# A change to a kernel

A Trainium2 kernel in raw Bass. Each change is traced through the code before it is run; then its result is given, and at the end why.

## The inputs

From the reference program:

~~~python
kernel_name = 'mk_adj_preln_d4_adj_r2_1e66c8'
~~~

The reference program's inputs, by name, type and shape:

~~~text
x: float32 [128, 64, 256]
adj: bool [128, 64, 64]
L0_gnn_Wq: float32 [256, 256]
L0_gnn_bq: float32 [256]
L0_gnn_Wk: float32 [256, 256]
L0_gnn_bk: float32 [256]
L0_gnn_Wv: float32 [256, 256]
L0_gnn_bv: float32 [256]
L0_gnn_Wo: float32 [256, 256]
L0_gnn_bo: float32 [256]
L1_gnn_Wq: float32 [256, 256]
L1_gnn_Wk: float32 [256, 256]
L1_gnn_Wv: float32 [256, 256]
L1_gnn_Wo: float32 [256, 256]
L1_gnn_bo: float32 [256]
L2_gnn_W: float32 [4, 256, 256]
L2_gnn_bW: float32 [4, 256]
L2_gnn_attn: float32 [4, 256, 256]
L2_gnn_A_w: float32 [256, 1024]
L2_gnn_fc_w: float32 [256, 256]
L2_gnn_g1_w: float32 [256, 256]
L2_gnn_g2_w: float32 [256, 256]
L2_gnn_gbias: float32 [256]
L3_gnn_map_w: float32 [256, 256]
L3_gnn_map_b: float32 [256]
L3_gnn_q_w: float32 [256, 256]
L3_gnn_q_b: float32 [256]
L3_gnn_k_w: float32 [256, 256]
L3_gnn_k_b: float32 [256]
L3_gnn_gcn_map_w: float32 [256, 256]
L3_gnn_gcn_map_b: float32 [256]
L3_gnn_gcn_W: float32 [32, 32]
~~~

## The kernel

This version passes the check below. Parts that the changes do not touch are left out, as marked.

~~~python
from contextlib import ExitStack
import math
import numpy as np
import concourse.bass as bass
from concourse import mybir
ALU = mybir.AluOpType
ACT = mybir.ActivationFunctionType
AX = mybir.AxisListType
F32 = mybir.dt.float32
F32R = mybir.dt.float32r
BF16 = mybir.dt.bfloat16
U8 = mybir.dt.uint8
P = 128
S = 64
D = 256
KC = D // P
PAIRS = 2
TOK = PAIRS * P
# ... lines 19 to 24 left out
BASE = 160
ROWS = BASE % LINE
HELD_BY_ROWS = (BASE + 64) % LINE
# ... lines 28 to 34 stand in the diff
        return ctx.enter_context(nc.sbuf_tensor(name, shape, dtype))
    pad = at // mybir.dt.size(dtype)
    flat = ctx.enter_context(nc.sbuf_tensor(name, [shape[0], pad + n], dtype, align_bytes=LINE))[:, pad:pad + n]
# ... lines 38 to 43 left out
        self.sem, self.per_group, self.base = sem, per_group, 0
# ... lines 45 to 47 left out
class Group:
    def __init__(self, reg, c):
        self.reg, self.c, self.slot = reg, c, c % 2
    def back(self, k):
        return Group(self.reg, self.c - k)
    def times(self, n):
        return self.c * n if self.reg is None else self.reg * (2 * n) + self.c * n
    def exists(self, groups):
        return self.reg is not None or 0 <= self.c < groups
def after(eng, signal, g, k=None, apart=None):
    k = signal.per_group if k is None else k
    c = g.c
    if g.reg is None and c >= signal.count:
        c, k = signal.count - 1, signal.per_group
    const = signal.base + signal.per_group * c + k
    if g.reg is not None:
        eng.wait_ge(signal.sem, g.reg * (2 * signal.per_group) + const)
        if apart is not None:
            eng.sem_inc(apart.waits_passed.sem, 1)
    elif c >= 0:
        eng.wait_ge(signal.sem, const)
def known(eng, signal, g, k=None, apart=None):
    if g.reg is None:
        after(eng, signal, g, k, apart)
def after_dma(eng, signals, g, apart=None):
    signal = signals[g.slot]
    const = signal.base + 8 * (g.c - g.slot) + 16
    if g.reg is None:
        if const > 0:
            eng.wait_ge(signal.sem, const)
    else:
        eng.wait_ge(signal.sem, g.reg * 16 + const)
        if apart is not None:
            eng.sem_inc(apart.waits_passed.sem, 1)
def run_steps(eng, step, groups, lag, ahead=0):
    head = (lag + 3) // 2 * 2
    body = (groups - head - ahead) // 2 * 2
    for s in range(head):
        step(Group(None, s))
    with eng.Fori(head // 2, (head + body) // 2) as i:
        step(Group(i, 0))
        step(Group(i, 1))
    for s in range(head + body, groups + lag):
        step(Group(None, s))
class Core:
    def __init__(self, nc, ctx, groups):
        self.nc, self.ctx, self.groups = nc, ctx, groups
# ... lines 95 to 97 left out
        self.ps = ctx.enter_context(nc.psum_tensor("banks", [P, 8, BANK], F32))
        self.x_res = tile(ctx, nc, "x_res", [P, 2, PAIRS, D], F32)
        self.y = tile(ctx, nc, "y", [P, 2, PAIRS, D], F32)
    def named_signal(self, name, per_group=1):
        if name not in self.signals:
            self.signals[name] = Signal(self.ctx.enter_context(self.nc.semaphore(name)), per_group)
# ... lines 104 to 110 left out
    def keep_busy(self, bank, n):
        for _ in range(n):
            self.nc.tensor.matmul(self.ps[:, bank, 0:P], self.ident, self.ident, start=True, stop=True)
# ... lines 114 to 126 left out
        self.sem = sem
# ... lines 128 to 134 left out
class LayerNorm:
    def __init__(self, core, ctx):
        nc = core.nc
        sb = lambda n, shape, dt=F32, at=HELD: tile(ctx, nc, f"ln_{n}", shape, dt, at)
        self.core, self.nc = core, nc
        self.ahead = 0
# ... lines 141 to 151 left out
        self.x_loaded, self.y_stored = d("x_loaded"), d("y_stored")
# ... lines 153 to 159 left out
        self.hT_hi_ready = s("hT_hi_ready")
        self.hT_lo_ready = s("hT_lo_ready")
        self.own_signals = [self.stats_ready, self.mean_var_ready, self.var_eps_ready, self.rstd_ready,
# ... lines 163 to 171 stand in the diff
    def group(self, g):
        if g.reg is None and not self.done <= g.c < GROUPS + self.ahead:
            return None
        return g
    def ready_f32(self, g):
        return self.next_f32 if g.reg is None and g.c >= GROUPS else self.want_f32
    def load(self, sp, g):
        after(sp, self.h_ready, g.back(2), apart=self.core)
        src, row = self.x_dram, g
        if g.reg is None and g.c >= GROUPS:
            src, row = self.next_dram, Group(None, g.c - GROUPS)
            after_dma(sp, self.y_stored, row)
        sp.dma_start(self.x[:, g.slot], tokens_of(src, row)).then_inc(self.x_loaded[g.slot].sem, 16)
    def statistics(self, dve, g, first):
# ... lines 186 to 189 left out
        after_dma(dve, self.x_loaded, g)
# ... lines 191 to 193 left out
    def variance(self, dve, g):
        nc, u = self.nc, g.slot
        after(dve, self.stats_ready, g, apart=self.core)
# ... lines 197 to 202 left out
        nc.vector.scalar_tensor_tensor(out=self.var_eps[:, u], in0=var, scalar=LN_EPS, in1=var, op0=ALU.add,
# ... lines 204 to 216 left out
    def apply(self, act, g):
        u = g.slot
        if g.reg is None:
            after_dma(act, self.x_loaded, g)
# ... lines 221 to 240 left out
    def evacuate_lo(self, dve, g, bank):
        u = g.slot
        after(dve, self.hT_hi_ready, g)
        self.nc.vector.tensor_tensor(self.hT_lo[:, u], self.core.ps[:, bank, :].rearrange("p (c t) -> p c t", c=KC),
                                     self.hT_hi[:, u], ALU.subtract).then_inc(self.hT_lo_ready.sem, 1)
# ... lines 246 to 252 left out
class EarlyLoads:
# ... lines 254 to 256 left out
    def issue(self, sp, g):
        if g.reg is None and self.FIRST <= g.c <= self.LAST:
            for dst, src in self.loads[g.c - self.FIRST::self.LAST - self.FIRST + 1]:
                sp.dma_start(dst, src).then_inc(self.loaded.sem, 16)
# ... lines 261 to 264 left out
def attention_layer(core, ln, tag, x_dram, y_dram, adj, matrices, biases, heads, static_mask, weights, loaded_early,
                    early, products=None, next_weights=None, following=None):
    nc, ps, groups = core.nc, core.ps, core.groups
    HD = D // heads
    HPC = P // HD
    NT = HPC // 2
    ROWS_OF_TILE = PAIRS * KC * 2
    BLOCKS = PAIRS * 2
    small_heads = NT == 2
# ... lines 274 to 276 left out
    with ctx:
        sb = lambda n, shape, dt=F32, at=HELD: tile(ctx, nc, f"{tag}_{n}", shape, dt, at)
        w_stage, w_hi, w_lo = weights.raw, weights.hi, weights.lo
        b_col = sb("b_col", [P, 3, KC])
# ... lines 281 to 294 left out
        if small_heads:
            oT = sb("oT", [P, 2, KC, TOK])
        oT_hi = sb("oT_hi", [P, 2, KC, TOK], F32R, ROWS)
        oT_lo = sb("oT_lo", [P, 2, KC, TOK], F32R, ROWS)
        x_res, y = core.x_res, core.y
# ... lines 300 to 302 left out
        x_res_loaded, adj_loaded, y_stored = d("x_res_loaded"), d("adj_loaded"), d("y_stored")
        allowed_ready = s("allowed_ready")
        mask_ready = s("mask_ready")
        q_in_psum, k_in_psum, v_in_psum = s("q_in_psum"), s("k_in_psum"), s("v_in_psum")
# ... lines 307 to 312 left out
        shifted_ready = s("shifted_ready" + sfx, NT)
# ... lines 314 to 318 left out
        oT_in_psum, oT_hi_ready, oT_lo_ready = s("oT_in_psum"), s("oT_hi_ready"), s("oT_lo_ready")
        proj_in_psum, x_bo_ready, y_ready = s("proj_in_psum"), s("x_bo_ready"), s("y_ready")
        used = ln.used + ["x_res_loaded", "adj_loaded", "y_stored", "mask_ready", "q_in_psum",
                          "k_in_psum", "v_in_psum", "q_ready", "k_bd_act_ready",
                          "v_act_ready", "v_dve_ready", "oT_in_psum", "oT_hi_ready", "oT_lo_ready", "proj_in_psum", "y_ready"]
# ... lines 324 to 327 left out
        used += [n + sfx for n in ("scores_in_psum", "smax_ready", "shifted_ready", "prob_ready",
                                   "probT_in_psum", "probT_ready", "rz_ready", "z_ready", "weighted_ready")]
        B_HT = 0
        B_OT = 6
        B_Q, B_K, B_V, B_PROJ = 1, 0 if small_heads else 2, 1, 3
        B_S = 2 if small_heads else 4
        B_PT = [4, 5] if small_heads else [2]
# ... lines 335 to 341 left out
        def heads_of_v(b, c):
            return ps[b * S:(b + 1) * S, B_V, :].rearrange("q (p n) -> q p n", p=PAIRS)[
# ... lines 344 to 346 left out
        g0 = Group(None, 0)
        if first:
            ln.done = 1
            matrix_loaded = [core.once(f"setup_matrix_{n}_" + tag) for n in range(4)]
# ... lines 351 to 356 stand in the diff
            if first:
                ln.load(sp, g0)
# ... lines 359 to 362 left out
            if bq is not None:
                for n, b in enumerate((bq, bk, bv)):
                    sp.dma_start(b_col[:, n], b).then_inc(w_loaded.sem, 16)
            sp.dma_start(bo_row[:], everywhere(bo)).then_inc(w_loaded.sem, 16)
            def step(g):
                gn = ln.group(g.back(-1))
                if g.reg is None and g.c == EarlyLoads.FIRST - 1:
                    after_dma(sp, y_stored, Group(None, -2))
                    after_dma(sp, y_stored, Group(None, -1))
                if gn is not None:
                    ln.load(sp, gn)
                if g.reg is None and g.c == EarlyLoads.FIRST:
# ... lines 375 to 381 left out
                if r.exists(groups):
                    after(sp, x_bo_ready, r.back(2), apart=core)
                    sp.dma_start(x_res[:, r.slot], tokens_of(x_dram, r)).then_inc(x_res_loaded[r.slot].sem, 16)
                e = g.back(3)
                if e.exists(groups):
                    after(sp, y_ready, e, apart=core)
                    sp.dma_start(tokens_of(y_dram, e), y[:, e.slot]).then_inc(y_stored[e.slot].sem, 16)
            run_steps(sp, step, groups, 3, ahead=2)
# ... lines 390 to 393 left out
        def _(pool):
            if first:
                pool.wait_ge(core.minus_half_ready.sem, 1)
                ln.root(pool, g0)
            pool.wait_ge(w_loaded.sem, 16 * n_loads)
# ... lines 399 to 405 stand in the diff
                                            ALU.subtract).then_inc(oT_lo_ready.sem, 1)
                if gn is not None:
# ... lines 408 to 415 left out
                if g.exists(groups):
                    after_dma(pool, adj_loaded, g, apart=core)
                    known(pool, scores_in_psum, g.back(2), apart=core)
                    if static_mask is None:
                        nc.gpsimd.tensor_scalar(mask[:, g.slot], adj_u8[:, g.slot], -1.0, MASKED,
                                                ALU.add, ALU.mult).then_inc(mask_ready.sem, 1)
                    else:
                        nc.gpsimd.tensor_scalar(allowed[:, g.slot], adj_u8[:, g.slot], -1.0, MASKED,
                                                ALU.add, ALU.mult).then_inc(allowed_ready.sem, 1)
# ... lines 425 to 429 left out
                if r.exists(groups):
                    after_dma(pool, x_res_loaded, r)
                    known(pool, y_ready, r.back(2))
                    nc.gpsimd.tensor_tensor(x_bo[:, r.slot], x_res[:, r.slot],
                                            bo_row[:].unsqueeze(1).to_broadcast([P, PAIRS, D]),
                                            ALU.add).then_inc(x_bo_ready.sem, 1)
            run_steps(pool, step, groups, 3 if small_heads else 2)
# ... lines 437 to 440 left out
        def _(act):
# ... lines 442 to 456 left out
            def step(g):
                gn = ln.group(g)
                e = g.back(3)
                if e.exists(groups):
                    known(act, proj_in_psum, e.back(2))
# ... lines 462 to 468 stand in the diff
                    else:
                        last = nc.scalar.activation(oT_hi[:, e.slot], ps[:, B_OT:B_OT + KC, 0:TOK], ACT.Copy)
                    last.then_inc(oT_hi_ready.sem, 1)
# ... lines 472 to 474 left out
                def exponential(t):
                    after(act, shifted_ready, c2, t + 1)
# ... lines 477 to 485 left out
                def evacuate_T(dst, bank, n):
                    if bq is None:
                        return nc.scalar.activation(dst[:, b1.slot], ps[:, bank, :].rearrange("p (c t) -> p c t", c=KC), ACT.Copy)
                    for c in range(KC):
                        last = nc.scalar.activation(dst[:, b1.slot, c], ps[:, bank, c * TOK:(c + 1) * TOK],
                                                    ACT.Identity, bias=b_col[:, n, c:c + 1], scale=1.0)
                    return last
                if not small_heads and c2.exists(groups):
# ... lines 494 to 496 left out
                if b1.exists(groups):
                    after(act, q_in_psum, b1)
                    known(act, scores_in_psum, b1.back(2))
                    evacuate_T(q, B_Q, 0).then_inc(q_ready.sem, 1)
                if small_heads and c2.exists(groups):
# ... lines 502 to 505 left out
                if small_heads and c2.exists(groups):
# ... lines 507 to 534 left out
        def _(dve):
            def rest_of_weight(n):
                dve.wait_ge(hi_split.sem, n + 1)
                nc.vector.tensor_tensor(w_lo[n], w_stage[:, n], w_hi[n],
                                        ALU.subtract).then_inc(lo_split.sem, 1)
# ... lines 540 to 552 left out
            def step(g):
                gn = ln.group(g)
                c2, b1, e = g.back(2), g.back(1), g.back(3)
                def softmax_shift(t):
# ... lines 557 to 561 left out
                    nc.vector.tensor_tensor(shifted[:, c2.slot, t].rearrange("q (a j) t -> q a j t", a=2), of_tile(t),
                                            top.unsqueeze(3).to_broadcast([P, 2, ROWS_OF_TILE // 2, S]),
                                            ALU.subtract).then_inc(shifted_ready.sem, 1)
                def split_oT():
                    after(dve, oT_hi_ready, e)
                    known(dve, proj_in_psum, e.back(2))
                    nc.vector.tensor_tensor(oT_lo[:, e.slot], ps[:, B_OT:B_OT + KC, 0:TOK],
                                            oT_hi[:, e.slot], ALU.subtract).then_inc(oT_lo_ready.sem, 1)
                def weights_of_rows(t):
                    after(dve, prob_ready, c2, t + 1)
                    known(dve, rz_ready, c2.back(2), t + 1)
                    nc.vector.reduce_sum(z[:, c2.slot, t], prob[:, c2.slot, t], AX.X).then_inc(z_ready.sem, 1)
# ... lines 574 to 579 stand in the diff
                        ln.statistics(dve, gn, first=True)
                    if prev is not None:
# ... lines 582 to 608 left out
                if following is not None and g.reg is None and g.c == groups + 2:
                    dve.wait_ge(early.loaded.sem, early.all)
                    for n in range(4):
                        dve.wait_ge(next_hi_split.sem, n + 1)
                        nc.vector.tensor_tensor(following.lo[n], following.raw[:, n], following.hi[n],
                                                ALU.subtract).then_inc(next_lo_split.sem, 1)
                if e.exists(groups):
                    after(dve, x_bo_ready, e)
                    after_dma(dve, y_stored, e.back(2))
                    after(dve, proj_in_psum, e)
                    nc.vector.tensor_tensor(y[:, e.slot], ps[:, B_PROJ, :].rearrange("q (p d) -> q p d", p=PAIRS),
                                            x_bo[:, e.slot], ALU.add).then_inc(y_ready.sem, 1)
# ... lines 621 to 626 left out
                if not small_heads and gn is not None:
# ... lines 628 to 633 left out
        def _(pe):
            pe.wait_ge(core.constants_ready.sem, 1)
            if first:
                for _ in range(WARM):
                    nc.tensor.matmul(ps[:, B_OT, 0:P], core.ident, core.ident, start=True, stop=True)
# ... lines 639 to 648 left out
            def project_T(n, src_hi, src_lo, bank):
                split_of(n)
                for oc in range(KC):
                    for c in range(KC):
                        last = mm3(nc, ps[:, bank, oc * TOK:(oc + 1) * TOK], weight(n), (src_hi, src_lo),
                                   c == 0, c == KC - 1,
                                   lambda w: w[:, c, oc * P:(oc + 1) * P], lambda a: a[:, c, :])
                return last
# ... lines 657 to 664 left out
            def step(g):
# ... lines 666 to 709 left out
                def queries():
                    known(pe, ln.hT_hi_ready, b1)
                    after(pe, v_act_ready, b1.back(1))
                    after(pe, ln.hT_lo_ready, b1)
                    known(pe, v_dve_ready, b1.back(1))
                    project_T(0, ln.hT_hi[:, b1.slot], ln.hT_lo[:, b1.slot], B_Q).then_inc(q_in_psum.sem, 1)
                def keys():
# ... lines 717 to 719 left out
                    project_T(1, ln.hT_hi[:, b1.slot], ln.hT_lo[:, b1.slot], B_K).then_inc(k_in_psum.sem, 1)
# ... lines 721 to 730 left out
                def project_out():
                    known(pe, oT_hi_ready, e)
                    known(pe, y_ready, e.back(1))
                    after(pe, oT_lo_ready, e)
                    if small_heads:
                        after(pe, shifted_ready, c2, 1)
                    project(3, oT_hi[:, e.slot], oT_lo[:, e.slot], B_PROJ).then_inc(proj_in_psum.sem, 1)
                def values(pairs):
                    if pairs[0] == 0:
                        after(pe, q_ready, b1)
                    last = project(2, ln.hT_hi[:, b1.slot], ln.hT_lo[:, b1.slot], B_V, pairs)
                    if pairs[-1] == PAIRS - 1:
                        last.then_inc(v_in_psum.sem, 1)
                if b1.exists(groups):
                    queries()
# ... lines 746 to 754 left out
                if b1.exists(groups):
                    keys()
# ... lines 757 to 763 stand in the diff
                    products.multiply(pe, (2, 3), early)
                if b1.exists(groups):
                    values((0, 1) if small_heads else (0,))
                if c2.exists(groups):
                    transpose_prob(0)
                if not small_heads and b1.exists(groups):
                    values((1,))
                if gn is not None:
                    known(pe, ln.hT_lo_ready, gn.back(1))
                    if small_heads:
                        after(pe, k_ready, b1)
                    ln.transpose(pe, gn, B_HT)
                if small_heads and c2.exists(groups):
                    transpose_prob(1)
                if EARLY_MASKS and b1.exists(groups):
                    known(pe, shifted_ready, c2, 1)
                    known(pe, mask_ready, b1)
                    if small_heads:
                        after(pe, y_ready, e)
                    for hp in range(EARLY_MASKS):
                        mask_bank(b1, hp)
                if c2.exists(groups):
# ... lines 786 to 788 left out
                    known(pe, oT_hi_ready, c2.back(1), apart=core)
                    known(pe, oT_lo_ready, c2.back(1), apart=core)
                    for t in range(NT):
                        after(pe, probT_ready, c2, t + 1, apart=core)
                        for p in range(PAIRS):
                            for b in range(2):
                                col = (2 * p + b) * S
                                for hp in range(HPC) if NT == 1 else (2 * t, 2 * t + 1):
                                    for c in range(KC):
                                        r = slice(c * S, (c + 1) * S)
                                        last = nc.tensor.matmul(
                                            ps[hp * HD:(hp + 1) * HD, B_OT + c, col:col + S], v[r, u, p, b, hp],
# ... lines 801 to 803 left out
                if products_in(g, 1):
                    products.multiply(pe, (4, 5), early)
# ... lines 806 to 812 stand in the diff
    sq = np.arange(S)
    r, f = sq // 8, sq % 8
# ... lines 815 to 831 left out
    core.ident_bf = tile(ctx, nc, "ident_bf", [P, P], BF16)
    core.static_mask = tile(ctx, nc, "static_mask", [P, ns], BF16)
    core.minus_half = tile(ctx, nc, "minus_half", [P, 16], F32)
    core.ident = c[:, 0:P]
    core.eye64 = c[:, P:P + S]
    core.not_eye64 = c[:, P + S:2 * P]
    core.waits_passed = core.once("waits_passed")
    core.constants_ready = core.once("constants_ready")
    core.minus_half_ready = core.once("minus_half_ready")
    loaded = core.once("constants_loaded")
    core.constants_loaded = loaded
# ... lines 843 to 850 left out
    core.load_constants, core.make_constants, core.make_minus_half = load, make, make_minus_half
class GatedGraphWeights:
    W_MAP, W_QT, W_KT, W_MAPT, W_GMAP = range(5)
    def __init__(self, core, ctx, square, w, b):
        self.core, self.square, self.w, self.b = core, square, w, b
        sb = lambda n, shape, dt=F32, at=HELD: tile(ctx, core.nc, f"l3_{n}", shape, dt, at)
        self.block_w = sb("block_w", [P, P])
        self.b_col = sb("b_col", [P, 4, KC])
# ... lines 859 to 868 left out
    def load(self, sp):
        HD = D // 8
        for i, name in enumerate(("map", "q", "k", "gmap")):
            sp.dma_start(self.b_col[:, i], self.b[name]).then_inc(self.loaded.sem, 16)
# ... lines 873 to 881 left out
    def fold(self, pe):
        nc, ps, w_stage, b_col, block_w = self.core.nc, self.core.ps, self.square.raw, self.b_col, self.block_w
# ... lines 884 to 893 left out
        for (i, bank), wt in zip(self.B_WIDE, (self.W_QT, self.W_KT)):
# ... lines 895 to 905 left out
        nc, ps, hi = self.core.nc, self.core.ps, self.square.hi
        for j, (i, bank) in enumerate(self.B_WIDE):
# ... lines 908 to 911 left out
    def split_lo(self, dve):
        nc, ps, hi, lo = self.core.nc, self.core.ps, self.square.hi, self.square.lo
        dve.wait_ge(self.folded.sem, 1)
        small = ps[:, self.B_SMALL, :]
        nc.vector.tensor_tensor(self.qk_bias[:], small[:, 0:2 * KC].rearrange("p (a c) -> p a c", a=2),
                                self.b_col[:, 1:3], ALU.add).then_inc(self.made.sem, 1)
        nc.vector.tensor_copy(self.sem_bias[:], small[:, D:2 * D]).then_inc(self.made.sem, 1)
        for j, (i, bank) in enumerate(self.B_WIDE):
            dve.wait_ge(self.hi_split.sem, j + 1)
            nc.vector.tensor_tensor(lo[i], ps[:, bank, :].rearrange("p (c n) -> p c n", c=KC), hi[i],
                                    ALU.subtract).then_inc(self.made.sem, 1)
        dve.wait_ge(self.hi_split.sem, 4)
        nc.vector.tensor_tensor(lo[2], self.square.raw[:, self.W_MAPT], hi[2], ALU.subtract).then_inc(self.made.sem, 1)
def gated_graph_layer(core, ln, x_dram, y_dram, adj, weights):
    nc, ps, groups = core.nc, core.ps, core.groups
# ... lines 927 to 929 left out
    NT = PAIRS
# ... lines 931 to 933 left out
    with ctx:
# ... lines 935 to 959 left out
        x_res, y = core.x_res, core.y
        s, d = core.named_signal, core.named_dma_signal
        x_res_loaded, adj_loaded, y_stored = d("x_res_loaded"), d("adj_loaded"), d("y_stored")
        mask_ready, keep_ready = s("mask_ready"), s("keep_ready")
        q_in_psum, k_in_psum, sem_in_psum, m_in_psum = s("q_in_psum"), s("k_in_psum"), s("v_in_psum"), s("m_in_psum")
# ... lines 965 to 972 left out
        shifted_ready = s("shifted_ready_of_2", 2)
# ... lines 974 to 980 left out
        o_in_psum, t_ready, y_ready = s("o_in_psum"), s("o_ready"), s("y_ready")
        used = ln.used + ["x_res_loaded", "adj_loaded", "y_stored", "mask_ready", "keep_ready", "q_in_psum", "k_in_psum",
# ... lines 983 to 986 left out
                          "probT_ready_of_2", "o_in_psum", "factor_steps", "o_ready", "y_ready"]
        B_HT = B_NT = B_K = 0
        B_M = B_SEM = 1
        B_S, B_Q, B_O = 2, 2, 6
        W = HPC * S
        preset = core.once("setup_preset_l3")
# ... lines 993 to 998 stand in the diff
        @block.sync
        def _(sp):
            def step(g):
                gn = ln.group(g.back(-1))
                if g.reg is None and g.c == EarlyLoads.FIRST - 1:
                    after_dma(sp, y_stored, Group(None, -2))
                    after_dma(sp, y_stored, Group(None, -1))
# ... lines 1006 to 1012 left out
                if r.exists(groups):
                    after(sp, y_ready, r.back(2), apart=core)
                    sp.dma_start(x_res[:, r.slot], tokens_of(x_dram, r)).then_inc(x_res_loaded[r.slot].sem, 16)
                e = g.back(3)
                if e.exists(groups):
                    after(sp, y_ready, e, apart=core)
                    sp.dma_start(tokens_of(y_dram, e), y[:, e.slot]).then_inc(y_stored[e.slot].sem, 16)
            run_steps(sp, step, groups, 3, ahead=2)
            for e in (groups - 2, groups - 1):
                after_dma(sp, y_stored, Group(None, e))
        @block.gpsimd
        def _(pool):
            nc.gpsimd.memset(v[:, :, :, :, :, HD:VW], 1.0).then_inc(preset.sem, 1)
            pool.wait_ge(core.constants_ready.sem, 1)
            def step(g):
# ... lines 1028 to 1031 left out
                if b1.exists(groups):
# ... lines 1033 to 1036 left out
                    nc.gpsimd.tensor_tensor(part16[:, u], m_sq[:, u, :, 0:16], m_sq[:, u, :, 16:32],
                                            ALU.add).then_inc(norm_parts.sem, 1)
                    after(pool, norm_parts, b1, 1)
                    nc.gpsimd.tensor_tensor(part8[:, u], part16[:, u, :, 0:8], part16[:, u, :, 8:16],
                                            ALU.add).then_inc(norm_parts.sem, 1)
                    after(pool, norm_parts, b1, 2)
                    nc.gpsimd.tensor_tensor(part4[:, u], part8[:, u, :, 0:4], part8[:, u, :, 4:8],
                                            ALU.add).then_inc(norm_parts.sem, 1)
                    after(pool, norm_parts, b1, 3)
                    nc.gpsimd.tensor_tensor(part2[:, u], part4[:, u, :, 0:2], part4[:, u, :, 2:4],
                                            ALU.add).then_inc(norm_parts.sem, 1)
                    after(pool, norm_parts, b1)
                    nc.gpsimd.tensor_tensor(norm_sq[:, u], part2[:, u, :, 0], part2[:, u, :, 1],
                                            ALU.add).then_inc(norm_sq_ready.sem, 1)
                    after(pool, norm_sq_ready, b1, apart=core)
                    nc.gpsimd.tensor_scalar(norm_cl[:, u], norm_sq[:, u], 1e-16, None, ALU.max).then_inc(norm_cl_ready.sem, 1)
                if c2.exists(groups):
                    after(pool, mask_ready, c2, apart=core)
                    known(pool, factor_steps, c2.back(2), apart=core)
                    nc.gpsimd.tensor_scalar(keep[:, c2.slot], mask[:, c2.slot, :, 0], 1.0 / MASKED, 1.0, ALU.mult,
                                            ALU.add).then_inc(keep_ready.sem, 1)
                if g.exists(groups):
                    after_dma(pool, adj_loaded, g)
# ... lines 1060 to 1063 left out
                if b1.exists(groups):
# ... lines 1065 to 1068 left out
                                            ALU.pow).then_inc(r_norm_ready.sem, 1)
                    after(pool, r_norm_ready, b1)
# ... lines 1071 to 1077 stand in the diff
                    nc.gpsimd.tensor_tensor(y[:, e.slot], t[:, e.slot], x_res[:, e.slot], ALU.add).then_inc(y_ready.sem, 1)
            run_steps(pool, step, groups, 3)
        @block.scalar
        def _(act):
            act.wait_ge(core.constants_ready.sem, 1)
            act.wait_ge(weights.made.sem, weights.MADE)
            def step(g):
                gn = ln.group(g)
                c2, b1 = g.back(2), g.back(1)
                def exponentials(i):
                    after(act, shifted_ready, c2, i + 1)
# ... lines 1089 to 1097 left out
                def with_bias(dst, bank, a):
                    for c in range(KC):
                        last = nc.scalar.activation(dst[:, b1.slot, c], ps[:, bank, c * TOK:(c + 1) * TOK], ACT.Identity,
# ... lines 1101 to 1108 left out
                if b1.exists(groups):
                    after(act, q_in_psum, b1)
                    known(act, scores_in_psum, b1.back(2))
                    with_bias(q, B_Q, 0).then_inc(q_ready.sem, 1)
# ... lines 1113 to 1126 left out
        def _(dve):
            dve.wait_ge(core.constants_ready.sem, 1)
            dve.wait_ge(weights.made.sem, weights.MADE)
            def step(g):
                gn = ln.group(g)
                c2, b1, e = g.back(2), g.back(1), g.back(3)
                def softmax_shift(i):
# ... lines 1134 to 1139 left out
                    nc.vector.tensor_tensor(by_bank(shifted[:, u, i]), of_tile(i, slice(0, W)),
                                            smax[:, u, i].rearrange("q (a j) -> q a j", a=2).unsqueeze(3).to_broadcast(
                                                [P, 2, HPC, S]), ALU.subtract).then_inc(shifted_ready.sem, 1)
# ... lines 1143 to 1150 left out
                def gate_output():
# ... lines 1152 to 1158 left out
                    nc.vector.tensor_tensor(den[:, u], o[:, :, :, HD], z[:, u], ALU.add).then_inc(factor_steps.sem, 1)
# ... lines 1160 to 1164 left out
                    for c in range(KC):
                        last = nc.vector.scalar_tensor_tensor(
                            out=t[:, u, :, c * P:(c + 1) * P].rearrange("q p (h e) -> q p h e", e=HD),
                            in0=o[:, c, :, 0:HD].rearrange("q (p h) e -> q p h e", p=PAIRS), scalar=0.0,
# ... lines 1169 to 1174 stand in the diff
                    of_heads = z[:, c2.slot].rearrange("q c (p i h) -> q i h p c", p=PAIRS, i=NT)[:, i]
                    nc.vector.reduce_sum(of_heads, prob[:, c2.slot, i].rearrange("q (h p c) t -> q h p c t", p=PAIRS, c=KC),
# ... lines 1177 to 1182 left out
                if b1.exists(groups):
                    known(dve, n_ready, b1.back(2))
                    after(dve, m_in_psum, b1)
                    nc.vector.tensor_tensor(m[:, b1.slot].rearrange("q (p h) e -> q p (h e)", p=PAIRS),
                                            ps[:, B_M, :].rearrange("q (p n) -> q p n", p=PAIRS),
                                            m_bias[:].unsqueeze(1).to_broadcast([P, PAIRS, D]), ALU.add).then_inc(m_ready.sem, 1)
# ... lines 1189 to 1199 left out
                if b1.exists(groups):
                    u = b1.slot
                    if b1.reg is None and b1.c == 0:
# ... lines 1203 to 1205 left out
                    for bb in range(2):
                        for c in range(KC):
                            r, cols = slice(bb * S, (bb + 1) * S), slice(c * P, (c + 1) * P)
                            last = nc.vector.tensor_tensor(
# ... lines 1210 to 1212 left out
                                sem_bias[r, cols].rearrange("q (h e) -> q h e", e=HD).unsqueeze(1).to_broadcast(
                                    [S, PAIRS, HPC, HD]), ALU.add)
# ... lines 1215 to 1220 left out
        def _(pe):
# ... lines 1222 to 1225 left out
            def project_T(i, g, bank):
                for oc in range(KC):
                    for c in range(KC):
                        last = mm3(nc, ps[:, bank, oc * TOK:(oc + 1) * TOK], weight(i), (ln.hT_hi[:, g.slot], ln.hT_lo[:, g.slot]),
                                   c == 0, c == KC - 1, lambda a: a[:, c, oc * P:(oc + 1) * P], lambda a: a[:, c, :])
                return last
# ... lines 1232 to 1261 left out
            def cosines(c2, b1):
                known(pe, nT_ready, c2, apart=core)
                after(pe, shifted_ready, c2, apart=core)
                after(pe, q_ready, b1, apart=core)
                by_head(W, nT, nT, True, c2.slot, cos_in_psum)
            def transpose_linked(c2, i):
                after(pe, linked_ready, c2, i + 1)
                known(pe, t_ready, c2.back(1))
# ... lines 1270 to 1273 left out
            def attend(e):
# ... lines 1275 to 1277 left out
                known(pe, t_ready, e.back(1), apart=core)
# ... lines 1279 to 1285 left out
                                                        linkedT[r, u, hp // 2, hp % 2 * PAIRS + p, bb * S:(bb + 1) * S],
                                                        v[r, u, p, bb, hp], start=True, stop=True, skip_group_check=True)
                last.then_inc(o_in_psum.sem, 1)
# ... lines 1289 to 1294 stand in the diff
                    attend(e)
                if b1.exists(groups):
                    known(pe, ln.hT_hi_ready, b1)
# ... lines 1298 to 1303 stand in the diff
                    nn = n[:, c2.slot].rearrange("q (p h) e -> q p (h e)", p=PAIRS)
                    for c in range(KC):
                        for p in range(PAIRS):
                            last = nc.tensor.transpose(ps[:, B_NT, c * TOK + p * P:c * TOK + (p + 1) * P],
# ... lines 1308 to 1315 stand in the diff
                    cosines(c2, b1)
                if b1.exists(groups):
# ... lines 1318 to 1327 left out
class GraphAttentionWeights:
    def __init__(self, core, ctx, w):
# ... lines 1330 to 1347 left out
        self.b_col = sb("b_col", [P, CH])
# ... lines 1349 to 1352 left out
        self.bank = lambda k: (4, 5, 6, 7, 1, 2)[k % 6]
# ... lines 1354 to 1358 left out
        self.core = core
        self.b_placed = core.once("setup_b_placed_l2")
        self.attn_wb_in_psum, self.attn_wb_ready = core.once("setup_attn_wb_psum_l2"), core.once("setup_attn_wb_l2")
        self.loads = ([(by_head(self.attn, h), by_head(rows(w["attn"]), h)) for h in range(H)]
                      + [(by_head(self.wb, h)[:, :, 0:D], by_head(rows(w["W"]), h)) for h in range(H)]
                      + [(self.sq[:, i], rows(w[name])) for i, name in enumerate(("fcT", "g1T", "g2T"))]
                      + [(self.wh_bias[:, 0:H * D], everywhere(w["b"])), (self.b_col[:], w["b_col"]),
# ... lines 1366 to 1370 left out
    def place_bias(self, dve, loaded_early):
        dve.wait_ge(loaded_early.loaded.sem, loaded_early.all)
        self.core.nc.vector.tensor_copy(self.wb[:, :, D], self.b_col[:]).then_inc(self.b_placed.sem, 1)
    def multiply(self, pe, chunks, loaded_early):
        nc, ps = self.core.nc, self.core.ps
# ... lines 1376 to 1392 left out
        nc, ps, H, CH = self.core.nc, self.core.ps, self.H, self.CH
# ... lines 1394 to 1408 left out
        nc, ps, CH, HD = self.core.nc, self.core.ps, self.CH, self.H * D
# ... lines 1410 to 1420 left out
    def split_lo(self, dve):
        nc, ps, H, CH, HD = self.core.nc, self.core.ps, self.H, self.CH, self.H * D
        dve.wait_ge(self.sq_split.sem, 1)
        nc.vector.tensor_tensor(self.sq_lo[:], self.sq[:], self.sq_hi[:], ALU.subtract)
        for k in range(CH):
# ... lines 1426 to 1429 left out
            nc.vector.tensor_tensor(self.wh_w_lo[:, jc, HD + h:HD + h + 1], src[:, D:D + 1],
                                    self.wh_w_hi[:, jc, HD + h:HD + h + 1], ALU.subtract).then_inc(self.g_used.sem, 1)
# ... lines 1432 to 1447 left out
def graph_attention_layer(core, ln, x_dram, y_dram, adjT, weights, loaded_early, next_weights):
    nc, ps, groups = core.nc, core.ps, core.groups
# ... lines 1450 to 1454 left out
    with ctx:
# ... lines 1456 to 1476 left out
        x_res, y = core.x_res, core.y
        s, d = core.named_signal, core.named_dma_signal
        x_res_loaded, adj_loaded, y_stored = d("x_res_loaded"), d("adj_loaded"), d("y_stored")
# ... lines 1480 to 1489 left out
        yT_in_psum, y_ready = s("proj_in_psum"), s("y_ready")
# ... lines 1491 to 1497 left out
        B_GATE, B_S = 3, 4
# ... lines 1499 to 1512 left out
        def _(sp):
            def step(g):
# ... lines 1515 to 1529 left out
                if r.exists(groups):
                    after(sp, y_ready, r.back(2), apart=core)
                    sp.dma_start(x_res[:, r.slot], tokens_of(x_dram, r)).then_inc(x_res_loaded[r.slot].sem, 16)
                e = g.back(3)
                if e.exists(groups):
                    after(sp, y_ready, e, apart=core)
                    sp.dma_start(tokens_of(y_dram, e), y[:, e.slot]).then_inc(y_stored[e.slot].sem, 16)
# ... lines 1537 to 1617 left out
        def _(dve):
            def step(g):
                gn = ln.group(g)
                c2, b1, e = g.back(2), g.back(1), g.back(3)
                def evacuate_g(h):
# ... lines 1623 to 1625 left out
                    nc.vector.tensor_tensor(gT[:, h], halves(B_G[h]), v_col[:, h].unsqueeze(2).to_broadcast([P, KC, TOK]),
                                            ALU.add).then_inc(g_ready.sem, 1)
                def evacuate_wh(i):
# ... lines 1629 to 1634 left out
                    nc.vector.tensor_tensor(wh[:, p, c0:c0 + n], ps[:, B_WH[i], 0:n], wh_bias[:, c0:c0 + n],
                                            ALU.add).then_inc(wh_ready.sem, 1)
                def split_hp(i):
# ... lines 1638 to 1640 left out
                    nc.vector.scalar_tensor_tensor(
                        out=in_cat(cat_lo, i), in0=of_two_heads(i), scalar=0.0,
                        in1=in_cat(cat_hi, i), op0=ALU.max, op1=ALU.subtract).then_inc(cat_lo_ready.sem, 1)
# ... lines 1644 to 1671 left out
                if e.exists(groups):
# ... lines 1673 to 1675 left out
                    nc.vector.tensor_tensor(y[:, e.slot], ps[:, B_YT, :].rearrange("q (p d) -> q p d", p=PAIRS),
                                            x_res[:, e.slot], ALU.add).then_inc(y_ready.sem, 1)
# ... lines 1678 to 1698 left out
                if c2.exists(groups):
                    known(dve, gate_in_psum, c2.back(1))
                    for c in range(KC):
                        after(dve, ha_hi_ready, c2, c + 1)
                        nc.vector.tensor_tensor(ha_lo[:, c], ha(c), ha_hi[:, c], ALU.subtract).then_inc(ha_lo_ready.sem, 1)
                if b1.exists(groups):
                    after(dve, hf_hi_ready, b1)
                    known(dve, gate_in_psum, b1.back(2))
                    nc.vector.tensor_tensor(hf_lo[:, b1.slot], halves(B_HF), hf_hi[:, b1.slot],
                                            ALU.subtract).then_inc(hf_lo_ready.sem, 1)
# ... lines 1709 to 1712 left out
        def _(pe):
            def step(g):
# ... lines 1715 to 1793 left out
                if e.exists(groups):
                    if not b1.exists(groups):
                        after(pe, wh_ready, Group(None, groups - 1))
                        core.keep_busy(B_G[0], 4 if c2.exists(groups) else 13)
                    after(pe, blend_steps, e)
                    known(pe, ln.hT_lo_ready, e.back(-2))
# ... lines 1800 to 1807 left out
                if c2.exists(groups):
                    known(pe, wh_ready, c2)
                    if not b1.exists(groups):
                        core.keep_busy(B_G[0], 4)
# ... lines 1812 to 1817 left out
                if gn is not None:
                    known(pe, y_ready, gn.back(3))
                    ln.transpose(pe, gn, B_HT)
                if c2.exists(groups):
                    if first_products(g.back(1)):
                        pe.wait_ge(aw_lo_ready.sem, 1)
                    if not b1.exists(groups):
                        core.keep_busy(B_G[0], 9)
# ... lines 1826 to 1841 left out
            core.keep_busy(B_G[0], 9)
    core.end_layer(used)
def build(nc, a, out):
    hidden = [nc.dram_tensor(f"hidden_{i}", (GROUPS * TOK, D), F32, kind="Internal").ap() for i in range(3)]
    x = [a["x"]] + hidden + [out]
    with ExitStack() as ctx:
        core = Core(nc, ctx, GROUPS)
        place_constants(core, ctx, a["constants"])
        ln = LayerNorm(core, ctx)
        square = SquareWeights(core, ctx, "square", 5)
        last = GatedGraphWeights(core, ctx, square, {k: a["L3_w_" + k] for k in ("map", "qT", "kT", "mapT", "gmap", "gcn_WT")},
                                 {k: a["L3_b_" + k] for k in ("map", "q", "k", "gmap", "map_row")})
# ... lines 1854 to 1860 stand in the diff
                            SquareWeights(core, l0, "l0", 4), None, l1_loads, following=square)
# ... lines 1862 to 1873 stand in the diff
    T = lambda w: np.ascontiguousarray(w.T)
    col = lambda b: np.ascontiguousarray(b.reshape(-1, P).T)
# ... lines 1876 to 1906 left out
~~~

## The check

Each version is built for the chip and then run in the instruction-level simulator with its race detector on. The run must end, and the outputs must be finite and agree with the reference within bounds. A version can fail by a data race, a semaphore race, a deadlock, NaN or inf, wrong values, a read of memory that it has not written, or a refusal by the build. The simulator fills memory that was never written with NaN and refuses most reads of bytes that still belong to an earlier tile. The race detector takes semaphore waits and drains, with what follows from them, as order. Queue order serves between TensorE's matmuls and transposes, except in the row-tile case below; on another engine it does not order a compute instruction's write after an earlier compute instruction's read, whatever the distance. It also counts as data races, when nothing orders them, two engines on one PSUM bank and 32-partition quadrant, reads included; two matmuls from different row tiles of one tiling mode into one bank and quadrant; and two Pool instructions in which different Q7 cores both read or both write the same 16 partitions, the cores being counted from each operand's start partition. A wait on an engine's compute instruction covers its earlier compute instructions. Most reads of SBUF or PSUM bytes last written under another tensor's name are refused, padding included.

## Change 1, to the kernel above

~~~diff
--- before.py
+++ after.py
@@ -28,7 +28,6 @@
 MOVED_BY_ROWS = (BASE + 192) % LINE
 HELD, MOVED = 0, 192
 GROUPS = 32
-AHEAD = 1
 def tile(ctx, nc, name, shape, dtype=F32, at=HELD):
     n = math.prod(shape[1:])
     if n < P:
@@ -163,9 +162,9 @@
                             self.shift_ready, self.h_ready, self.hT_in_psum, self.hT_hi_ready, self.hT_lo_ready]
         self.used = ["x_loaded", "ln_stats_ready", "ln_mean_var_ready", "ln_var_eps_ready", "ln_rstd_ready",
                      "ln_shift_ready", "ln_h_ready", "hT_in_psum", "hT_hi_ready", "hT_lo_ready"]
-    def start_layer(self, x_dram, want_f32, next_dram, next_f32):
+    def start_layer(self, x_dram, want_f32, next_dram, next_f32, ahead):
         self.done = self.ahead
-        self.ahead = 0 if next_dram is None else AHEAD
+        self.ahead = ahead
         self.x_dram, self.want_f32, self.next_dram, self.next_f32 = x_dram, want_f32, next_dram, next_f32
         for signal in self.own_signals:
             signal.count = GROUPS + self.ahead
@@ -351,6 +350,8 @@
         n_loads -= 4 if first else 0
         def products_in(g, k):
             return products is not None and g.reg is None and g.c == groups + k
+        def in_tail(g):
+            return g.reg is None and g.c > groups
         block = ctx.enter_context(nc.Block())
         @block.sync
         def _(sp):
@@ -399,7 +400,7 @@
             def step(g):
                 gn = ln.group(g)
                 c2, e = g.back(2), g.back(3)
-                if small_heads and e.exists(groups):
+                if small_heads and e.exists(groups) and not in_tail(g):
                     after(pool, oT_hi_ready, e)
                     known(pool, proj_in_psum, e.back(2))
                     nc.gpsimd.tensor_tensor(oT_lo[:, e.slot], oT[:, e.slot], oT_hi[:, e.slot],
@@ -462,7 +463,7 @@
                     known(act, oT_lo_ready, e.back(2))
                     after(act, oT_in_psum, e)
                     if small_heads:
-                        for dst in (oT_hi, oT):
+                        for dst in (oT_hi,) if in_tail(g) else (oT_hi, oT):
                             for c in range(KC):
                                 last = nc.scalar.activation(dst[:, e.slot, c], ps[:, B_OT + c, 0:TOK],
                                                             ACT.Identity, bias=b_col[:, 2, c:c + 1], scale=1.0)
@@ -574,6 +575,14 @@
                     after(dve, z_ready, c2, t + 1)
                     known(dve, weighted_ready, c2.back(2), t + 1)
                     nc.vector.reciprocal(rz[:, c2.slot, t], z[:, c2.slot, t]).then_inc(rz_ready.sem, 1)
+                if small_heads and in_tail(g) and e.exists(groups):
+                    after(dve, oT_hi_ready, e)
+                    after(dve, oT_lo_ready, e.back(1))
+                    for c in range(KC):
+                        last = nc.vector.scalar_tensor_tensor(
+                            out=oT_lo[:, e.slot, c], in0=ps[:, B_OT + c, 0:TOK], scalar=b_col[:, 2, c:c + 1],
+                            in1=oT_hi[:, e.slot, c], op0=ALU.add, op1=ALU.subtract)
+                    last.then_inc(oT_lo_ready.sem, 1)
                 if small_heads:
                     prev = ln.group(g.back(1))
                     if gn is not None:
@@ -757,7 +766,7 @@
                 if small_heads and not b1.exists(groups) and e.exists(groups):
                     after(pe, v_act_ready, c2)
                     after(pe, v_dve_ready, c2)
-                    core.keep_busy(B_V, 9 if c2.exists(groups) else 13)
+                    core.keep_busy(B_V, 4 if c2.exists(groups) else 7)
                 if e.exists(groups):
                     project_out()
                 if products_in(g, 1):
@@ -806,7 +815,7 @@
             run_steps(pe, step, groups, 3)
             if products is not None:
                 products.fold(pe)
-            after(pe, ln.hT_lo_ready, Group(None, groups))
+            after(pe, ln.hT_lo_ready, Group(None, groups + ln.ahead - 1))
             core.keep_busy(B_HT, 13)
     core.end_layer(used)
 def static_masks():
@@ -993,6 +1002,8 @@
         def of_tile(i, cols):
             banks = slice(B_S + 2 * i, B_S + 2 * i + 2)
             return ps[:, banks, cols].rearrange("q a (j t) -> q a j t", t=S)
+        def is_last(e):
+            return e.reg is None and e.c == groups - 1
         def by_bank(a):
             return a.rearrange("q (a j) t -> q a j t", a=2)
         block = ctx.enter_context(nc.Block())
@@ -1071,7 +1082,7 @@
                     known(pool, nT_in_psum, b1.back(2))
                     nc.gpsimd.tensor_tensor(n[:, u], m[:, u], r_norm[:, u].unsqueeze(2).to_broadcast([P, PAIRS * heads, HD]),
                                             ALU.mult).then_inc(n_ready.sem, 1)
-                if e.exists(groups):
+                if e.exists(groups) and not is_last(e):
                     after_dma(pool, x_res_loaded, e)
                     after_dma(pool, y_stored, e.back(2))
                     after(pool, t_ready, e)
@@ -1169,6 +1180,12 @@
                             in1=factor[:, u, c].rearrange("q (p h) -> q p h", p=PAIRS).unsqueeze(3).to_broadcast([P, PAIRS, HPC, HD]),
                             op0=ALU.max, op1=ALU.mult)
                     last.then_inc(t_ready.sem, 1)
+                    if is_last(e):
+                        after_dma(dve, x_res_loaded, e)
+                        after_dma(dve, y_stored, e.back(2))
+                        after(dve, y_ready, e.back(1))
+                        after(dve, t_ready, e)
+                        nc.vector.tensor_tensor(y[:, u], t[:, u], x_res[:, u], ALU.add).then_inc(y_ready.sem, 1)
                 def sum_of_prob(i):
                     after(dve, prob_ready, c2, i + 1)
                     known(dve, factor_steps, c2.back(2))
@@ -1289,6 +1306,9 @@
             def step(g):
                 gn = ln.group(g)
                 c2, b1, e = g.back(2), g.back(1), g.back(3)
+                def queries():
+                    after(pe, shifted_ready, c2, 1)
+                    project_T(0, b1, B_Q).then_inc(q_in_psum.sem, 1)
                 if c2.exists(groups):
                     scores(c2)
                 if e.exists(groups):
@@ -1298,6 +1318,9 @@
                     known(pe, sem_ready, b1.back(1))
                     after(pe, ln.hT_lo_ready, b1)
                     project(2, b1, B_M).then_inc(m_in_psum.sem, 1)
+                q_early = g.reg is None and g.c == 2
+                if q_early:
+                    queries()
                 if c2.exists(groups):
                     after(pe, n_ready, c2)
                     known(pe, ln.hT_lo_ready, c2.back(-1))
@@ -1308,8 +1331,8 @@
                                                        nn[:, p, c * P:(c + 1) * P], core.ident)
                     last.then_inc(nT_in_psum.sem, 1)
                 if b1.exists(groups):
-                    after(pe, shifted_ready, c2, 1)
-                    project_T(0, b1, B_Q).then_inc(q_in_psum.sem, 1)
+                    if not q_early:
+                        queries()
                     after(pe, nT_ready, c2)
                     project_T(1, b1, B_K).then_inc(k_in_psum.sem, 1)
                 if c2.exists(groups):
@@ -1854,7 +1877,7 @@
         l1_matrices = (a["L1_Wq"], a["L1_Wk"], a["L1_Wv"], a["L1_Wo"])
         l1_loads = EarlyLoads(core, "early_l1", [(square.raw[:, n], rows(w)) for n, w in enumerate(l1_matrices)])
         with ExitStack() as l0:
-            ln.start_layer(x[0], False, x[1], False)
+            ln.start_layer(x[0], False, x[1], False, 2)
             attention_layer(core, ln, "l0", x[0], x[1], a["adj"],
                             (a["L0_WqT"], a["L0_WkT"], a["L0_WvT"], a["L0_WoT"]),
                             (a["L0_bq"], a["L0_bk"], a["L0_bv"], a["L0_bo"]), 8, core.static_mask,
@@ -1862,12 +1885,12 @@
         with ExitStack() as l2:
             graph_weights = GraphAttentionWeights(core, l2, {k[3:]: v for k, v in a.items() if k.startswith("L2_")})
             l2_loads = EarlyLoads(core, "early_l2", graph_weights.loads + last.loads)
-            ln.start_layer(x[1], False, x[2], True)
+            ln.start_layer(x[1], False, x[2], True, 1)
             attention_layer(core, ln, "l1", x[1], x[2], a["adj"], l1_matrices,
                             (None, None, None, a["L1_bo"]), 4, None, square, l1_loads, l2_loads, graph_weights, last)
-            ln.start_layer(x[2], True, x[3], False)
+            ln.start_layer(x[2], True, x[3], False, 1)
             graph_attention_layer(core, ln, x[2], x[3], a["adjT"], graph_weights, l2_loads, last)
-        ln.start_layer(x[3], False, None, False)
+        ln.start_layer(x[3], False, None, False, 0)
         gated_graph_layer(core, ln, x[3], x[4], a["adj"], last)
 def layout(t):
     n = {k: np.ascontiguousarray(v) for k, v in t.items()}
~~~

### Trace

1. Hunks in order.
 - `AHEAD` goes; `start_layer` takes `ahead`: 2, 1, 1, 0 for the four layers. Touches `ln.x`, hT slots, bank 0 and the LayerNorm semaphores.
 - `in_tail(g)` is added. For small heads (layer 0) at g = 33, 34 Pool no longer splits oT and ACT writes only `oT_hi`. DVE writes `oT_lo` from banks 6, 7, `b_col` and `oT_hi`, and increments `oT_lo_ready`.
 - `keep_busy(B_V, ...)` drops to 4 or 7 matmuls in bank 1.
 - The closing PE wait becomes group `groups + ln.ahead - 1`, before `keep_busy(B_HT, 13)`.
 - Gated layer: the last `y` add moves from Pool to DVE (`y`, `t`, `x_res`, `y_ready`).
 - Gated layer: `queries()`, bank 2, comes earlier at g = 2 only.

2. Layer 0 lookahead, loads. For SP, `run_steps(sp, step, groups, 3, ahead=2)` gives head 6, body 24 (steps 6..29) and unrolled steps 30..34. Step g loads g+1, so step 31 loads group 32 and step 32 loads group 33; step 33 asks for 34, which `group` refuses. Load 33 waits `h_ready` of 31, the last user of x slot 1, then `y_stored` for row 1: slot 1, `0 + 8*(1-1) + 16 = 16`, the first store of that slot. It is the right DRAM row and is ordered. Consumers wait x_loaded[1] >= 8*32+16 = 272, which is increment 17 of slot 1 (groups 1, 3, ..., 33). This agrees.

3. Does layer 1 count right? `done` becomes 2, so groups 0 and 1 are skipped. `end_layer` is left out. The old version needed group 32 of one layer to be group 0 of the next, which fixes the base advance at 32 groups. So group 33 is group 1: `hT_lo_ready` wanted at 32+1+1 = 34, and layer 0 makes 34. Layer 1's first load is group 2 at SP step 1: it waits `h_ready` of group 0 (value 33, made by group 32), and its x_loaded[0] target is 256+16+16 = 288. Layer 0 left 17*16 = 272, and one more load gives 288. Closed.

4. Are hT buffers of group 33 safe? At PE step 33, `ln.transpose(pe, gn, B_HT)` follows `known(pe, ln.hT_lo_ready, gn.back(1))`, group 32, and `after(pe, k_ready, b1)` with b1 = 32, clamped by `c >= signal.count` to 31. So bank 0 (B_HT and B_K) is free. Slot 1 of hT was last read by the projections of group 31 at PE step 32, ahead of these transposes on PE, whose queue order serves. In layer 1, group 2's transpose at PE step 2 follows group 0's projections in step 1, so slot 0 is free too.

5. Is group 33 finished inside layer 0? `prev = ln.group(g.back(1))` is 33 at DVE step 34. The body under it (582 to 608) is left out; `evacuate_lo` is the function that makes `hT_lo_ready`. Pool goes to step 34 with lag 3 and PE likewise. PE's closing wait is now for group 33, so `keep_busy(B_HT, 13)` cannot meet the DVE or ACT reads of bank 0. For layer 1 the expression gives 32, the old value.

6. DVE oT split, banks. Step 33 has e = 30, step 34 has e = 31. ACT's loop is `(oT_hi,)`, so `oT_hi_ready` follows its last read of banks 6, 7; DVE waits it with `after(dve, oT_hi_ready, e)`. Can PE write meanwhile? The attention at step 33 for c2 = 31 waits `known(pe, oT_hi_ready, c2.back(1), ...)` and the same for `oT_lo_ready`, both group 30. The second is now DVE's increment, made after its reads. No two engines share a bank here.

7. Split, buffers and semaphore. `oT_lo` slot 0 was written by Pool for e = 28 and read by PE's projection 28. DVE waits `oT_lo_ready` of 29, which covers Pool's earlier write, and had waited `proj_in_psum` of 28 before its `y` at step 31. For e = 31, projection 29 was waited at step 32. Pool still makes groups 0..29 (g = 32 is not `> groups`), 30 increments; DVE makes 31 and 32 only after waiting for the preceding count. No wait can be met by the wrong producer. `b_col` reaches DVE through ACT, which reads it before `oT_hi_ready`.

8. Split, legality and value. in0 is fp32 PSUM, in1 is SBUF, the scalar is [P,1] SBUF, all from partition 0: one PSUM tensor input, the limit the Trainium skill gives for VectorE (PSUM page), and equal start quadrants. The output is SBUF F32R. The value is (ps + bias) - hi, what ACT's second copy minus hi gave. `oT` is not written in the tail and Pool no longer reads it there.

9. Can the split lock up DVE? It stands first in step 33 and needs ACT's start of step 33, hence `oT_in_psum` of 30, at PE's end of step 32. PE step 32 needs `hT_lo_ready` of 31 (prev at DVE step 32), h of 32, and `probT_ready` of 30. If h of 32 depended on DVE's step 33 `prev` part, this would be a cycle. Those lines are left out; the visible `statistics(dve, gn, first=True)` is on gn, and queries at step g need `hT_lo_ready` of g-1, which fits `prev` being the low evacuation alone. Nothing printed closes a cycle. PE step 33 then needs only DVE step 33 work, in order.

10. `keep_busy` in bank 1 still follows `v_act_ready` and `v_dve_ready`; fewer filler matmuls change no data.

11. Gated last `y`. At step 34, e = 31, unrolled (DVE loop ends at 31). DVE waits x_res, the store of 29 from y slot 1, `y_ready` of 30 and `t_ready` of 31. The last is a same-engine read after write, and the Trainium skill (VectorE page) says the DRAIN after every DVE op does not cover that, so a wait or an explicit drain is needed, and the wait is there. Pool's last increment is for 30; DVE's is the 32nd and ordered after it. Pool's 30 needs `t_ready` of 30, DVE's step 33: no cycle. SP's store of 31 waits `y_ready`.

12. Early queries at g = 2: c2 = 0, b1 = 1. hT of 1 was waited just before, by `known(pe, ln.hT_hi_ready, b1)` and `after(pe, ln.hT_lo_ready, b1)`. Bank 2 holds scores tile 0, freed by the same `shifted_ready` wait inside `queries`. Keys still wait `nT_ready`, and cosines wait `q_ready`.

13. Could the shift of group 0 need nT? PE now waits for it before the n transposes. The shift needs scores, issued first in the step, and `m_in_psum` comes before the new place too. Who evacuates nT is left out; only a DVE evacuation placed ahead of the shift would lock. `softmax_shift` is printed without such a wait, though its first lines are left out.

14. Weighing. Every printed count, slot and bank wait agrees. The riskiest access is DVE reading banks 6, 7 in the tail, closed by PE's `known(pe, oT_lo_ready, c2.back(1), apart=core)`. The remaining doubt is a cycle through left-out lines (steps 9, 13). The forecast is a pass.

Verdict before the run: it passes the check (chance of passing: 82 in 100).

### Result

The version passed the check.

## Why change 1 passed

A near version failed with a data race:

~~~text
PsumBankConflict: PSUM bank conflict (core 0): PE WRITE(banks) and the earlier DVE READ(banks) both use PSUM bank 0, partitions 0-31, and nothing orders them: the earlier instruction is DVE instruction #600 and engine PE is only synchronized with DVE instructions through #599.
Prior Instruction I-1098 : DVE TensorTensor wait:S[hT_hi_ready]>=34 out=[dt.float32r@ln_hT_lo_set+552:[[1064, 128], [1, 512]]] in=[dt.float32@banks_set:[[4096, 128], [1, 512]], dt.float32r@ln_hT_hi_set+552:[[1064, 128], [1, 512]]] op=AluOpType.subtract  update:S[hT_lo_ready]++1
[cut]
~~~

From that version to this one:

~~~diff
--- before.py
+++ after.py
@@ -816,5 +816,5 @@
             if products is not None:
                 products.fold(pe)
-            after(pe, ln.hT_lo_ready, Group(None, groups))
+            after(pe, ln.hT_lo_ready, Group(None, groups + ln.ahead - 1))
             core.keep_busy(B_HT, 13)
     core.end_layer(used)
~~~

The easiest place to break is the end of layer 0. With `ahead` at 2, group 33 is also normalised there. Its transposes land in bank 0, and DVE's `evacuate_lo` reads that bank late. PE then runs `core.keep_busy(B_HT, 13)`, which writes bank 0.

The wait before it decides. `after` asks for `signal.base + signal.per_group * c + k`. In the near version `Group(None, groups)` gives 32 + 1 = 33, so only group 32 is covered. With `groups + ln.ahead - 1` the group is 33 and the value 34, the last increment layer 0 makes.

The near run's message fits. The DVE subtract waits `S[hT_hi_ready]>=34`, which is group 33, and writes offset 552, which is 40 + 512, slot 1. PE is synchronised only through DVE #599, while that read is #600: one instruction short. The PE instruction is cut from the message; it is likely the first of the closing `keep_busy` matmuls.

The rule comes from the message and the PSUM page of the Trainium skill: two engines on one bank and 32-partition quadrant must be ordered, and on the chip a collision raises an error.

In layer 1, `ahead` is 1 and both expressions give group 32. The kernel before the change also had one group ahead, so `Group(None, groups)` was exact there.

The trace in hindsight. Step 5 decided it: it names the closing wait for group 33 and the bank 0 reads that it protects, which the near run confirms.

Step 9 is false in "PE step 33 then needs only DVE step 33 work": that step also waits `known(pe, oT_hi_ready, e)` and `after(pe, v_act_ready, c2)`, which ACT supplies.

Step 14 calls the DVE reads of banks 6 and 7 "the riskiest access"; the one fault a run shows lay in bank 0.

Steps 3, 5, 9, 11 and 13 rested partly on left-out lines (`end_layer`, the `prev` part, the gated DVE's `run_steps`, the first lines of `softmax_shift`). The pass settles the doubts of steps 9 and 13: no cycle was met in the simulator.

To carry over. When a layer's lookahead grows, recheck each closing wait that names a fixed last group: before PE reuses a PSUM bank, the wait must reach the last group that another engine still reads from it.
